# A change to a kernel

A Trainium2 kernel in raw Bass. Each change is traced through the code before it is run; then its result is given, and at the end why.

## The inputs

From the reference program:

~~~python
kernel_name = 'mk_gnn_preln_d4_gnn_r16_098c9e'
~~~

The reference program's inputs, by name, type and shape:

~~~text
x: float32 [3125, 256]
src: int32 [103125]
dst: int32 [103125]
edge_weight: float32 [103125]
L0_gnn_W1: float32 [256, 256]
L0_gnn_W2: float32 [256, 256]
L0_gnn_b: float32 [256]
L1_gnn_W: float32 [256, 256]
L1_gnn_b: float32 [256]
L1_gnn_W1: float32 [256, 256]
L1_gnn_b1: float32 [256]
L1_gnn_W2: float32 [256, 256]
L1_gnn_b2: float32 [256]
L2_gnn_W0: float32 [256, 256]
L2_gnn_b0: float32 [256]
L2_gnn_W1: float32 [256, 256]
L2_gnn_b1: float32 [256]
L2_gnn_gamma: float32 [256]
L2_gnn_beta: float32 [256]
L3_gnn_W: float32 [256, 256]
L3_gnn_attn_l: float32 [4, 64]
L3_gnn_attn_r: float32 [4, 64]
~~~

## The kernel

This version passes the check below. Parts that the changes do not touch are left out, as marked.

~~~python
import concourse.bass as bass
from concourse import mybir
import math
from contextlib import ExitStack
F32 = mybir.dt.float32
I32 = mybir.dt.int32
BF16 = mybir.dt.bfloat16
F32R = mybir.dt.float32r
ALU = mybir.AluOpType
ACT = mybir.ActivationFunctionType
AX = mybir.AxisListType
P = 128
N = 3125
D = 256
NT = -(-N // P)
NP = NT * P
# ... lines 17 to 22 left out
G = 26
# ... lines 24 to 26 left out
NGS = -(-EC // GS)
# ... lines 28 to 37 left out
CELLS = NP * NP
# ... lines 39 to 42 left out
H = 4
HD = D // H
FW = HD + 1
def skewed(eng, n, main, late=None, begun=False):
# ... lines 47 to 60 left out
def overlapped(eng, step):
    assert NT % 2
    m = NT // 2
    step((0, 0, 0), None)
    with eng.Fori(0, m - 3) as i:
        step((2 * i + 1, 1, i), (2 * i, 0))
        step((2 * i + 2, 0, i + 1), (2 * i + 1, 1))
    step((NT - 6, 1, m - 3), (NT - 7, 0))
# ... lines 69 to 76 stand in the diff
    return TURNS.get(k, k) if isinstance(k, int) else k
class Chain:
    def __init__(self, eng, sem):
        self.eng, self.sem, self.n, self.rounds = eng, sem, 0, 0
# ... lines 81 to 83 left out
    def after(self):
        self.eng.wait_ge(self.sem, self.rounds + self.n)
# ... lines 86 to 92 left out
        self.n, self.rounds = start + n * per, 0
class Shared:
    pass
def build(nc, x_in, src, dst, ew, first, firstw, iota, spot, dstg, vecs, cols, w0, w1, w2, w3, out):
    ctx = ExitStack()
    sems = {}
    def sem(name):
        if name not in sems:
            sems[name] = ctx.enter_context(nc.semaphore(name))
        return sems[name]
    with ctx:
        def sb(name, shape, dt=F32, c=ctx):
            return c.enter_context(nc.sbuf_tensor(name, shape, dt))
        table = nc.dram_tensor("table", [CELLS + EP + P * P, 2], F32)
# ... lines 107 to 111 left out
        psum = ctx.enter_context(nc.psum_tensor("psum", [P, 8, 512], F32))
        xs = sb("xs", [P, NT, D])
        hx = sb("hx", [P, NT, D + 1])
        ident = sb("ident", [P, P])
# ... lines 116 to 135 left out
        shared.first, shared.firstw = first, firstw
        shared.vecs, shared.cols, shared.w0 = vecs, cols, w0
# ... lines 138 to 140 left out
        shared.psum, shared.xs = psum, xs
        shared.hx, shared.ident, shared.rso = hx, ident, rso
# ... lines 143 to 154 left out
        aside = 2 * 2 * 4 * P
# ... lines 156 to 160 left out
def phase_edges_and_l0(nc, sem, sb, a):
    psum, xs, hx, ident, rso, dinv = a.psum, a.xs, a.hx, a.ident, a.rso, a.dinv
# ... lines 163 to 167 left out
    with ctx:
        def buf(name, shape, dt=F32):
            return sb(name, shape, dt, ctx)
# ... lines 171 to 181 left out
        tk = buf("tk", [P, 2, NT, P, 2])
# ... lines 183 to 188 left out
        ct, cb = half(0), half(1)
        wt = region[:, 2, :].rearrange("p (j s) -> p j s", j=NT)
# ... lines 191 to 198 left out
        io2, hlo, lob, hib, first, firstw = pieces(
# ... lines 200 to 217 left out
        row, ones, tile_k = buf("row", [1, 3 * NGS]), buf("ones", [1, NT]), buf("tilek", [NT, 1])
# ... lines 219 to 223 left out
        hk = buf("hk", [P, D])
# ... lines 225 to 235 left out
        g1 = buf("g1", [P, D])
# ... lines 237 to 264 left out
        def _(eng):
            rows = lambda t: t.rearrange("(p c) -> p c", p=P)
# ... lines 267 to 307 left out
                    eng.wait_ge(sem("ag"), 13 * (NT - 3) + 14)
                else:
                    eng.wait_ge(sem("wt"), k + 1)
# ... lines 311 to 331 left out
        def _(eng):
            made = [0]
# ... lines 334 to 355 left out
                    eng.wait_ge(sem("cols"), chunks)
# ... lines 357 to 374 left out
        def _(eng):
# ... lines 376 to 470 left out
                eng.sem_inc(sem("cols"), 1)
# ... lines 472 to 474 left out
            def dedupe(c):
# ... lines 476 to 513 left out
                to = slice(S0 + c * P, S0 + c * P + P)
# ... lines 515 to 518 left out
                eng.sem_inc(sem("cols"), 1)
# ... lines 520 to 535 left out
            eng.sem_inc(sem("row"), 1)
# ... lines 537 to 548 left out
            eng.sem_inc(sem("row"), 1)
# ... lines 550 to 572 left out
            def onehot(g, s, r):
                cols = lambda t: t[:, bass.ds(G * g, G)].unsqueeze(1)
                if not (isinstance(g, int) and g == 0):
                    eng.wait_ge(sem("hfree"), g)
                eng.tensor_tensor(hlo[:, s, :, :], cols(lobp).to_broadcast([P, P, G]), io2, ALU.is_equal).then_inc(sem("hot"), 1)
# ... lines 578 to 615 left out
            do(eng.memset(acc[:, :, :], 0.0))
            do(eng.tensor_reduce(a.most[:, :], valT[:, :, 0], AX.X, ALU.max))
# ... lines 618 to 625 stand in the diff
                    if n < 12:
                        part, more = acc[:, n % 2, 512 * (n // 2):512 * (n // 2) + 512], pL[:, n % 3, :]
                    else:
                        part, more = acc[:, :, 3072:NP], pL[:, 0, 0:2 * P].rearrange("p (o s) -> p o s", o=2)
                    eng.wait_ge(sem("ag"), 13 * j + n + 2)
                    eng.tensor_tensor(part, part, more, ALU.add).then_inc(sem("af"), 1)
                def folded(j, g):
                    eng.wait_ge(sem("run_t"), by_pe(j, 1))
                    eng.tensor_copy(gT, pgT).then_inc(sem("run"), 1)
                    eng.wait_ge(sem("run_t"), by_pe(j, 2))
                    eng.tensor_copy(g[:, :], pg1).then_inc(sem("run"), 1)
                def itself(w):
                    eng.tensor_tensor(w, w, ident[:, :], ALU.add).then_inc(sem("diag"), 1)
                def own(of=None):
                    j, z = of or prev
                    ch2.n, ch2.rounds = 0, j
                    eng.wait_ge(sem("g1"), j + 1)
                    at = tile_at(j)
                    ch2.do(eng.tensor_tensor(row(xs, at), row(xs, at), bc[:, 1, :], ALU.add))
                    ch2.after()
                aside = last or own_at_once
                def fill(*chunks):
# ... lines 648 to 662 stand in the diff
                    do(eng.tensor_scalar(q[:, :], pq[:, 0:D], one(rso), None, ALU.mult))
                    do(eng.tensor_scalar(msk[:, :], pq[:, D:D + 1], 0.0, None, ALU.is_gt))
                    after()
                    eng.wait_ge(sem("hk"), k + 1)
                    do(eng.tensor_tensor(ab[:, 0, :], q[:, :], hk[:, :], ALU.add))
                    after()
                    eng.tensor_tensor(ab[:, 1, :], q[:, :], hk[:, :], ALU.mult).then_inc(sem("ab"), 1)
                if aside:
                    itself(tk[:, s, at, :, 1])
                def spread_scale(g):
                    j, z = prev
                    eng.wait_ge(sem("af"), 3 + 13 * j + 2 * g + 2)
                    for c in range(2):
# ... lines 676 to 682 stand in the diff
                if prev and not aside:
                    own()
                if cur:
# ... lines 686 to 688 left out
                    do(eng.scalar_tensor_tensor(out=e2[:, :], in0=e1[:, :], scalar=0.01, in1=e1[:, :], op0=ALU.mult, op1=ALU.max))
# ... lines 690 to 696 stand in the diff
                    do(eng.reciprocal(nrm[:, 3:4], nrm[:, 2:3]))
                    after()
                    do(eng.scalar_tensor_tensor(out=row(xs, at), in0=e2[:, :], scalar=nrm[:, 3:4], in1=row(xs, at),
# ... lines 700 to 702 left out
                    do(eng.bn_stats(st1[:, :], row(xs, at)))
                    after()
                    eng.sem_inc(sem("pass"), 1)
# ... lines 706 to 712 stand in the diff
                    do(eng.tensor_tensor(ln1[:, 2:3], ln1[:, 1:2], one(dinv), ALU.mult))
                    after()
                    do(eng.scalar_tensor_tensor(out=ln1[:, 3:4], in0=mv1[:, 0:1], scalar=-1.0, in1=ln1[:, 2:3],
# ... lines 716 to 728 stand in the diff
        @block.scalar
        def _(eng):
            kf = lambda t: t.rearrange("(p c) -> p c", p=P)
            eng.dma_start(first, a.first).then_inc(sem("ld"), 16)
# ... lines 733 to 743 left out
            def windows(c):
# ... lines 745 to 749 left out
                if c > 1:
                    eng.wait_ge(sem("cols"), c)
                eng.dma_start(kb[:, s, :], cut(keyflat, KF + e)).then_inc(sem(f"base{s}"), 16)
                eng.dma_start(ewb[:, s, :], cut(a.ew, e)).then_inc(sem(f"base{s}"), 16)
                with eng.Fori(0, blocks) as b:
                    eng.wait_ge(sem(f"free{s}"), (c // 2) * blocks + b + 1)
                    for to, t, off in ((win[:, s, 0, :], keyflat, SH * b + (KF + e + 1)),
                                       (win[:, s, 1, :], keyflat, (KF + e - SH) - SH * b),
                                       (ewin[:, s, :], a.ew, SH * b + (e + 1))):
                        eng.dma_start(to[:, 0:P + SH - 1], window(t, off)).then_inc(sem(f"win{s}"), 16)
# ... lines 760 to 762 left out
                    eng.activation(ewp[:, s, 0:P + SH - 1], ewin[:, s, 0:P + SH - 1], ACT.Copy).then_inc(sem(f"inp{s}"), 1)
            def following(to, t, off):
                base = t[bass.ds(off, P)]
                reach = bass.AP(tensor=base.tensor, offset=base.offset, ap=[[S0, P], [1, S0 + SH - 1]])
                eng.dma_start(to, reach).then_inc(sem("win_o"), 16)
# ... lines 768 to 775 left out
            eng.activation(io2, io[:, :].unsqueeze(2).to_broadcast([P, P, G]), ACT.Copy).then_inc(sem("io2"), 1)
            eng.wait_ge(sem("ldx"), 32)
            aside = [hk[:, :], q[:, :], ab[:, 0, :], ab[:, 1, :]]
            for t in range(NT):
                if t > 3:
                    eng.wait_ge(sem("sum"), t - 3)
                eng.activation(aside[t % 4], xs[:, t, :], ACT.Copy, accum_out=rstd[:, t:t + 1]).then_inc(sem("sum"), 1)
            eng.wait_ge(sem("sum"), NT)
            eng.activation(mv[:, :, 0], rstd[:, :], ACT.Copy, scale=-1.0 / D).then_inc(sem("sum"), 1)
            eng.wait_ge(sem("sum"), NT + 1)
            for t in range(NT):
                if t > 3:
                    eng.wait_ge(sem("sum"), NT + 1 + t - 3)
                eng.activation(aside[t % 4], xs[:, t, :], ACT.Square, bias=mv[:, t, 0:1], accum_out=mv[:, t, 1:2]).then_inc(sem("sum"), 1)
            eng.wait_ge(sem("stat"), 1)
            eng.activation(od3[:, 0, :], od2[:, 0, :], ACT.Sqrt).then_inc(sem("stat_r"), 1)
            eng.wait_ge(sem("sum"), 2 * NT + 1)
            eng.activation(shift[:, :], mv[:, :, 1], ACT.Sqrt, bias=eps[:, :], scale=1.0 / D).then_inc(sem("stat_r"), 1)
# ... lines 794 to 796 left out
            eng.sem_inc(sem("wt"), 2)
# ... lines 798 to 800 left out
            for t in range(NT):
                eng.activation(hx[:, t, 0:D], xs[:, t, :], ACT.Relu, bias=od3[:, 1, t:t + 1], scale=od3[:, 0, t:t + 1])\
# ... lines 803 to 806 left out
            def take(k, g):
                w = min(4, NT - 4 * g)
# ... lines 809 to 841 stand in the diff
                    eng.wait_ge(sem("ct_out"), 16 * k)
                eng.activation(ct, tk[:, s, :, :, 0], ACT.Copy).then_inc(sem("ct"), 1)
                eng.wait_ge(sem("ct"), k + 3)
                eng.sem_inc(sem("pass"), 1)
                eng.dma_start(counts_t[:, :, bass.ds(at, 1), :].rearrange("j p k s -> p (j k) s"), ct).then_inc(sem("ct_out"), 16)
                eng.wait_ge(sem("abt"), k + 1)
                eng.activation(abT[:, :, :].rearrange("p c n -> p (c n)"), pab, ACT.Copy).then_inc(sem("abfree"), 1)
                if not (isinstance(k, int) and k == 0):
                    eng.wait_ge(sem("cb_out"), 16 * k)
                eng.activation(cb, cs, ACT.Copy).then_inc(sem("cb"), 1)
# ... lines 852 to 859 stand in the diff
            for g in range(3):
                take(0, g)
            overlapped(eng, step)
# ... lines 863 to 867 left out
        def _(eng):
            mm = lambda o, l, r_, st, sp: eng.matmul(o, l, r_, start=st, stop=sp, skip_group_check=True)
# ... lines 870 to 875 left out
            def opening():
# ... lines 877 to 884 left out
                def weights(m, b):
                    eng.wait_ge(sem("we_o"), 8 * b + m + 3)
                    mm(pW[:, 0:some], ident[:, :], wF[:, m % 2, 0:some], False, False).then_inc(sem("wf_o"), 1)
                begun = zeros(True, False)
                begun[1].then_inc(sem("ef_o"), 2)
                begun[2].then_inc(sem("wf_o"), 2)
# ... lines 891 to 901 left out
            def dedupe(c):
# ... lines 903 to 915 left out
                first = zeros(True, False)
# ... lines 917 to 933 left out
            eng.wait_ge(sem("row"), 1)
            eng.matmul(psum[0:NT, 3, 0:3 * NGS], ones[:, :], row[:, :], start=True, stop=True).then_inc(sem("spread"), 1)
            mm(ph, identb[:, :], zbb[:, 0:4 * NT], True, False).then_inc(sem("hfree"), 1)
            eng.wait_ge(sem("row"), 2)
            eng.transpose(needp, needf[:, :], ident[0:NT, 0:NT]).then_inc(sem("spread"), 1)
# ... lines 939 to 944 left out
            mm(ph, identb[:, :], zbb[:, 0:4 * NT], False, True).then_inc(sem("deg"), 1)
# ... lines 946 to 960 left out
            def turn_g(j, g):
                eng.wait_ge(sem("g1"), j + 1)
                for c in range(2):
                    last = eng.transpose(pgT[:, c * P:(c + 1) * P], g[:, c * P:(c + 1) * P], ident[:, :])
                last.then_inc(sem("run_t"), 1)
            def fold(j):
                eng.wait_ge(sem("run"), by_dve(j, 1))
# ... lines 968 to 974 stand in the diff
                    for g in range(7):
                        eng.wait_ge(sem("tv"), 14 + 7 * k + g + 1)
                        for j in range(4 * g, min(NT, 4 * g + 4)):
                            if isinstance(k, int) and k == 0:
                                eng.wait_ge(sem("u"), j + 1)
                            mul = mm(pq, cs[:, j, :], hx[:, j, :], j == 0, j == NT - 1)
                        if g == 0:
# ... lines 982 to 995 stand in the diff
                            mul = mm(pL[:, n % 3, :], g[:, n % 2 * P:n % 2 * P + P], of[:, 4 * (n // 2):4 * (n // 2) + 4, :], True, True)
                        else:
                            for o in range(2):
                                mul = mm(pL[:, 0, o * P:o * P + P], g[:, o * P:o * P + P], of[:, NT - 1, :], True, True)
                        mul.then_inc(sem("ag"), 1)
# ... lines 1001 to 1010 left out
                if prev and not cur:
                    turn_g(prev[0], hk)
                    for g, bank in enumerate(a.SPREAD_BANK):
                        for i in range(4):
                            eng.transpose(psum[:, bank, i * P:(i + 1) * P], dinv[:, 4 * g + i:4 * g + i + 1].to_broadcast([P, P]), ident[:, :])
                    fold(prev[0])
# ... lines 1017 to 1028 stand in the diff
                if prev:
                    gathered(range(cuts[1], cuts[2]))
                dense()
# ... lines 1032 to 1041 stand in the diff
                        turn(k + 1, 1 - s, g)
            eng.sem_inc(sem("ag"), 1)
            eng.wait_ge(sem("cols"), QB)
# ... lines 1045 to 1047 left out
            overlapped(eng, step)
def phase_l12(nc, sem, sb, a, f):
    psum, xs, hx, ident = a.psum, a.xs, a.hx, a.ident
    flat2 = lambda t: t.rearrange("p a d -> p (a d)")
    with ExitStack() as ctx:
        def buf(name, shape, dt=F32):
            return sb(name, shape, dt, ctx)
        s_ = lambda n: sem("l2_" + n)
        JC, NB, LAG = 5, 3, 3
        NQ = -(-NT // 4)
        tiles = lambda g: range(4 * g, min(NT, 4 * g + 4))
        real = lambda g: min(N, (4 * g + 4) * P) - 4 * g * P
        first = lambda g: min(4 * g, 3 * g + 4)
# ... lines 1061 to 1066 stand in the diff
        m_ = lambda n: sem("m_" + n)
        acc, wz, wo, bz, dinv = a.acc, a.wz, a.wo, a.bz, a.dinv
# ... lines 1069 to 1076 left out
        pD = lambda n, i: psum[:, 1 + 2 * (n % 2) + i, :]
        hidden_of = lambda n, m: a.zT_first[:, n, m, :] if n < 2 else zT[:, n % 2, m, 0:wide(n)]
# ... lines 1079 to 1085 stand in the diff
        yT = hx[:, :, :].rearrange("p t d -> p (t d)")[:, 0:2 * NP].rearrange("p (o s) -> p o s", o=2)
        h3 = zT[:, :, :, :].rearrange("p a b n -> p (a b n)").rearrange("p (r d) -> p r d", d=D)
# ... lines 1088 to 1103 left out
        def _(eng):
            eng.dma_start(w[:, :, :], a.w2.rearrange("(c p) o -> p c o", p=P)).then_inc(s_("par"), 16)
            eng.dma_start(b1[:, :], a.vecs[3:4, :].to_broadcast([P, D])).then_inc(s_("par"), 16)
            eng.dma_start(col[:, :], a.cols).then_inc(s_("par"), 16)
            for n in range(NQ * JC):
                g, j0 = n // JC, JC * (n % JC)
                nt = len(batch(g))
                if n >= NB:
                    eng.wait_ge(s_("sum"), n - NB + 1)
                for t, d in ((ca, a.counts_b), (cb, a.counts_t)):
                    eng.dma_start(t[n % NB][:, 0:nt, :, :].rearrange("p k j d -> p k (j d)"),
                                  d.ap()[first(g):first(g) + nt, :, j0:j0 + JC, :].rearrange("k p j d -> p k (j d)"))\
                       .then_inc(s_(f"c{n % NB}"), 16)
# ... lines 1117 to 1208 left out
        def _(eng):
            mm = lambda o, l, r_, st, sp: eng.matmul(o, l, r_, start=st, stop=sp, skip_group_check=True)
# ... lines 1211 to 1227 left out
            def turn(n, i, two):
                if n or i:
                    eng.wait_ge(m_("hT"), 2 * n + i)
                for c in range(2):
                    for q, t in enumerate(two):
                        eng.wait_ge(m_("hx"), t + 1)
                        last = eng.transpose(pA[:, (c * len(two) + q) * P:(c * len(two) + q + 1) * P], hx[:, t, c * P:(c + 1) * P], ident[:, :])
                last.then_inc(m_("T"), 1)
            def neighbour(n, i, two):
# ... lines 1237 to 1239 left out
                for q, t in enumerate(two):
                    for c in range(2):
# ... lines 1242 to 1248 stand in the diff
                for i in range(2):
                    final(n, i)
            eng.wait_ge(s_("par"), 48)
            for n in range(NM):
# ... lines 1253 to 1264 left out
                for i, two in turns:
# ... lines 1266 to 1268 left out
                    if i == 0 and n >= NM - 2:
# ... lines 1270 to 1276 stand in the diff
                    for o in range(2):
                        own_product(g, o)
                if n == 0:
                    eng.wait_ge(m_("low"), (NT + 1) // 2)
# ... lines 1281 to 1287 stand in the diff
                    for j in range(JC):
# ... lines 1289 to 1291 left out
                else:
                    for o in range(2):
                        for j in range(JC):
# ... lines 1295 to 1340 left out
        def _(eng):
# ... lines 1342 to 1349 left out
            def add(n):
                nt = len(batch(n // JC))
# ... lines 1352 to 1359 stand in the diff
                factor = pS[:, 0:wide(n)] if n > 2 else psum[:, a.SPREAD_BANK[n], :]
# ... lines 1361 to 1378 left out
            def take(n):
                for i, two in pairs_of(n):
                    eng.wait_ge(m_("NB"), 2 * n + i + 1)
# ... lines 1382 to 1385 left out
            def lower(n):
                for i, two in pairs_of(n):
                    eng.wait_ge(m_("up"), 2 * n + i + 1)
                    eng.tensor_tensor(flat2(zr[:, 1, two.start:two.stop, :]), zz[:, i, 0:len(two) * D],
                                      flat2(zr[:, 0, two.start:two.stop, :]).bitcast(F32), ALU.subtract).then_inc(m_("low"), 1)
# ... lines 1391 to 1466 left out
            def normal(n):
                eng.wait_ge(s_("sd"), n + 1)
                line(normed[n], s_("ln"))
# ... lines 1470 to 1511 left out
def counts_again(nc, sem, sb, a):
    psum, ident = a.psum, a.ident
    NG_ = -(-NT // 4)
    s_ = lambda n: sem("ca_" + n)
    with ExitStack() as ctx:
        tk = sb("ca_tk", [P, 2, NT, P, 2], F32, ctx)
        cs = sb("ca_cs", [P, 2, NT, P], F32, ctx)
        rows = a.table.ap()[0:CELLS, :].rearrange("(k p c) w -> k p (c w)", k=NT, p=P)
# ... lines 1520 to 1558 left out
def l2_exact(nc, sem, sb, a, f):
    psum, xs, hx, ident = a.psum, a.xs, a.hx, a.ident
    flat2 = lambda t: t.rearrange("p a d -> p (a d)")
    with ExitStack() as ctx:
        def buf(name, shape, dt=F32):
            return sb(name, shape, dt, ctx)
        s_ = lambda n: sem("l2x_" + n)
        JC, NB, LAG = 5, 2, 3
# ... lines 1567 to 1569 left out
        rows = lambda t: min(P, N - t * P)
        ca = buf("l2xc", [P, NB, 4, JC, P])
        cb = buf("l2xp", [P, NB, 4, JC, P, 2])
# ... lines 1573 to 1590 left out
        def _(eng):
# ... lines 1592 to 1595 left out
            for n in range(NQ * JC):
                g, j0 = n // JC, JC * (n % JC)
                nt = len(tiles(g))
# ... lines 1599 to 1655 left out
        def _(eng):
            mm = lambda o, l, r_, st, sp: eng.matmul(o, l, r_, start=st, stop=sp, skip_group_check=True)
# ... lines 1658 to 1677 left out
            for n in range(NQ * JC):
                g, j0 = n // JC, JC * (n % JC)
                cols = real(g)
# ... lines 1681 to 1690 left out
                for j in range(JC):
                    nt = len(tiles(g))
# ... lines 1693 to 1732 left out
        def _(eng):
# ... lines 1734 to 1747 left out
            def add(n):
                nt = len(tiles(n // JC))
# ... lines 1750 to 1752 left out
                eng.tensor_tensor(here, here, there, ALU.add).then_inc(s_("sum"), 1)
# ... lines 1754 to 1821 left out
            def normal(g):
                eng.wait_ge(s_("sd"), g + 2)
                line(slice(4 * g, 4 * g + len(tiles(g))))
# ... lines 1825 to 1853 left out
RANGES = [(0, 12), (12, 13)]
BLOCK = 5
PASSES = [(h, r) for h in range(H) for r in range(len(RANGES))]
# ... lines 1857 to 1884 left out
        f.sc, f.sc02, f.rr = (a.small[:, scores * n:scores * n + scores].rearrange("p (t h) -> p t h", t=NT) for n in range(3))
# ... lines 1886 to 1901 left out
    def sem(name):
        if name not in sems:
            sems[name] = ctx.enter_context(nc.semaphore(name))
        return sems[name]
# ... lines 1906 to 1914 left out
    def sem(name):
        if name not in sems:
            sems[name] = left.pop()
        return sems[name]
    return sem
def l3_fast(nc, sem, sb, a, f, out):
    psum, xs, hx, ident = a.psum, a.xs, a.hx, a.ident
    ftx, sc, edges, rr = f.ftx, f.sc, f.edges, f.rr
    rrows = nc.dram_tensor("ratio_rows", [H, NP], F32)
    s_ = lambda n: sem("l3f_" + n)
    with ExitStack() as ctx:
        def buf(name, shape, dt=F32):
            return sb(name, shape, dt, ctx)
# ... lines 1928 to 1934 stand in the diff
        oT, dT = buf("oT", [P, 2, 4 * P]), buf("dT", [P, 4 * P])
        den, rden = buf("fden", [P, MOST]), buf("frden", [P, MOST])
        low = buf("flow", [P, MOST, HD])
# ... lines 1938 to 1944 stand in the diff
            end = 3 * c + 3 if c < 3 else RANGES[r][1]
            return 3 * c * P, min(end * P, N - RANGES[r][0] * P)
        size = lambda r, c: piece(r, c)[1] - piece(r, c)[0]
        longest = lambda r, cs: max(size(r, c) for c in cs)
        rows = lambda t: min(P, N - t * P)
        FIRST_HALVES = ((0, 6), (6, RANGES[0][1]))
        ROWS_AT, TURN_AT, DIVIDE_AT, POSITIVE_AT, FINISH_AT = 6, 3, 8, 13, 16
# ... lines 1952 to 1955 left out
        def _(eng):
            def load(m):
                t0, nt = RANGES[PASSES[m // NB][1]]
                j0 = m % NB * BLOCK
                if m > NC:
                    eng.wait_ge(s_("w"), BLOCK * (m - NC) + BLOCK + 1)
                eng.dma_start(cj[:, m % NC, 0:nt, :, :].rearrange("p k j d -> p k (j d)"),
                              a.counts_b.ap()[t0:t0 + nt, :, j0:j0 + BLOCK, :].rearrange("k p j d -> p k (j d)")).then_inc(s_(f"cj{m % NC}"), 16)
            def widen(p):
                h, r = PASSES[p]
                lo, n = RANGES[r][0] * P, RANGES[r][1] * P
                eng.dma_start(rb[:, p % 2, 0:n], rrows.ap()[h:h + 1, lo:lo + n].to_broadcast([P, n])).then_inc(s_(f"rb{p % 2}"), 16)
            def store(p):
                h, r = PASSES[p]
                t0, nt = RANGES[r]
                t1 = min(NT - 1, t0 + nt)
                eng.wait_ge(s_("x"), p + 1)
                eng.dma_start(out[t0 * P:t1 * P, column(h)].rearrange("(t p) d -> p t d", p=P), xs[:, t0:t1, column(h)]).then_inc(s_("out"), 16)
                if t1 < t0 + nt:
                    eng.dma_start(out[t1 * P:N, column(h)], xs[0:N - t1 * P, t1, column(h)]).then_inc(s_("out"), 16)
            for p in range(len(PASSES)):
                for b in range(NB):
# ... lines 1978 to 1985 stand in the diff
                if p:
                    store(p - 1)
            h, (t0, nt) = PASSES[-1][0], RANGES[PASSES[-1][1]]
# ... lines 1989 to 1993 left out
            eng.dma_start(out[(NT - 1) * P:N, column(h)], xs[0:N - (NT - 1) * P, NT - 1, column(h)]).then_inc(s_("out"), 16)
            eng.wait_ge(s_("out"), 16 * (len(PASSES) + H + 1))
        @block.gpsimd
        def _(eng):
            eng.wait_ge(s_("exp"), 2)
# ... lines 1999 to 2002 left out
        def _(eng):
            eng.wait_ge(s_("z"), 1)
            eng.activation(qs[:, :, :], rr[:, :, 0:H], ACT.Exp, scale=0.8).then_inc(s_("exp"), 1)
            eng.activation(e2[:, :, :], rr[:, :, 0:H], ACT.Exp, scale=0.2).then_inc(s_("exp"), 1)
            nt = RANGES[0][1]
# ... lines 2008 to 2018 stand in the diff
                eng.wait_ge(s_("m"), NT * (LAST + 1))
                eng.wait_ge(s_("turned"), LAST)
                for bank in range(2):
                    n = longest(r, (2 * bank, 2 * bank + 1))
                    eng.activation(oT[:, bank, 0:n], acc[LAST % 2][:, bank, 0:n], ACT.Copy).then_inc(s_("oT"), 1)
                eng.wait_ge(s_("x"), LAST)
                for b, (lo, hi) in enumerate(HALVES):
                    eng.wait_ge(s_("ev"), LAST + 1 + b)
                    eng.activation(low[:, lo:hi, :], o[:, t0 + lo:t0 + hi, column(h)], ACT.Relu, scale=-1.0).then_inc(s_("low"), 1)
                    eng.wait_ge(s_("low"), LAST + 1 + b)
                    eng.activation(low[:, lo:hi, :], low[:, lo:hi, :], ACT.Exp, scale=-1.0).then_inc(s_("elu"), 1)
            for p, (h, r) in enumerate(PASSES[:LAST]):
                t0, nt = RANGES[r]
# ... lines 2032 to 2034 left out
                for bank in range(2):
                    n = longest(r, (2 * bank, 2 * bank + 1))
                    eng.activation(oT[:, bank, 0:n], acc[p % 2][:, bank, 0:n], ACT.Copy).then_inc(s_("oT"), 1)
                n = longest(r, range(4))
                eng.activation(dT[:, 0:n], sums[p % 2][:, 0:n], ACT.Copy).then_inc(s_("oT"), 1)
# ... lines 2040 to 2051 left out
                eng.activation(low[:, 0:nt, :], o[:, span(r), column(h)], ACT.Relu, scale=-1.0).then_inc(s_("low"), 1)
                eng.wait_ge(s_("low"), p + 1)
                eng.activation(low[:, 0:nt, :], low[:, 0:nt, :], ACT.Exp, scale=-1.0).then_inc(s_("elu"), 1)
            last_pass()
        @block.vector
        def _(eng):
# ... lines 2058 to 2069 left out
            def divide(p):
                t0, nt = RANGES[PASSES[p][1]]
# ... lines 2072 to 2093 left out
            for p, (h, r) in enumerate(PASSES):
                nt = RANGES[r][1]
# ... lines 2096 to 2124 left out
            t0, nt = RANGES[r]
# ... lines 2126 to 2158 left out
            finish_half(0)
            positive_half(1)
# ... lines 2161 to 2174 stand in the diff
                    eng.wait_ge(s_("oT"), 3 * p + bank + 1)
                    n = longest(r, (2 * bank, 2 * bank + 1))
                    for lo in range(0, n, P):
                        eng.transpose(acc[p % 2][0:min(P, n - lo), bank, lo:lo + P], oT[:, bank, lo:min(n, lo + P)], ident[:, :])
# ... lines 2179 to 2199 left out
            for p, (h, r) in enumerate(PASSES):
                if p > 1:
# ... lines 2202 to 2209 stand in the diff
                        eng.wait_ge(s_("ft_first"), k + 1)
# ... lines 2211 to 2227 left out
def l3_tail(nc, sem, sb, a, out):
    xs, o = a.xs, a.hx[:, :, 0:D]
    s_ = lambda n: sem("l3t_" + n)
    with ExitStack() as ctx:
# ... lines 2232 to 2250 left out
        def _(eng):
            for c, t in enumerate(parts):
                eng.wait_ge(s_("neg"), c + 1)
                eng.activation(neg[:, t, :], neg[:, t, :], ACT.Exp).then_inc(s_("elu"), 1)
# ... lines 2255 to 2262 left out
def l3_general(nc, sem, sb, a, ftx, sc, sc02, rr):
    psum, hx, ident = a.psum, a.hx, a.ident
    rows = nc.dram_tensor("rows", [2 * H, NP], F32)
    rrows = nc.dram_tensor("rrows", [2 * H, NP], F32)
    s_ = lambda n: sem("l3g_" + n)
    flat2 = lambda t: t.rearrange("p a d -> p (a d)")
    with ExitStack() as ctx:
        def buf(name, shape, dt=F32):
            return sb(name, shape, dt, ctx)
# ... lines 2272 to 2278 left out
        rsb = buf("rsb", [2 * H, NP])
        pR = psum[:, 4:6, :]
# ... lines 2281 to 2340 left out
            eng.sem_inc(s_("rr"), 1)
# ... lines 2342 to 2347 left out
    with ExitStack() as ctx:
        def buf(name, shape, dt=F32):
            return sb(name, shape, dt, ctx)
# ... lines 2351 to 2376 left out
        def _(eng):
            def head(h, u, i):
                def step(cur, prev):
                    if cur:
                        k, s, half = cur
                        eng.wait_ge(s_(f"rb{u}"), 32 * i + 32)
                        eng.wait_ge(s_("mm"), NT * h + k + (4 if isinstance(k, int) else 1))
                        eng.activation(t4[:, s, :], rb[:, u, 0, :], ACT.Identity,
                                       bias=flat2(sc[:, bass.ds(k, 1), bass.ds(h, 1)])).then_inc(s_("t1"), 1)
                    if prev:
                        k, s, half = prev
                        eng.wait_ge(s_("mx"), NT * h + k + 1)
                        eng.activation(t4[:, s, :], t4[:, s, :], ACT.Exp).then_inc(s_("ex"), 1)
# ... lines 2390 to 2392 left out
        def _(eng):
            eng.sem_inc(s_("ev"), 2)
            eng.sem_inc(s_("pm"), 2)
            def head(h, u, i):
                def step(cur, prev):
                    if cur:
                        k, s, half = cur
                        eng.wait_ge(s_("t1"), NT * h + k + 1)
                        eng.scalar_tensor_tensor(out=t4[:, s, :], in0=rb[:, u, 1, :],
                                                 scalar=flat2(sc02[:, bass.ds(k, 1), bass.ds(h, 1)]),
                                                 in1=t4[:, s, :], op0=ALU.add, op1=ALU.max).then_inc(s_("mx"), 1)
                    if prev:
                        k, s, half = prev
                        eng.wait_ge(s_("ex"), NT * h + k + 1)
                        loads = (NT - NT // 2, NT // 2)[s % 2]
                        eng.wait_ge(s_(f"cj{s % 2}"), 16 * (loads * h + half + 1))
                        eng.scalar_tensor_tensor(out=t4[:, s, :], in0=t4[:, s, :], scalar=1.0,
                                                 in1=cj[:, s % 2, :, :].rearrange("p k d -> p (k d)"),
                                                 op0=ALU.min, op1=ALU.mult).then_inc(s_("pm"), 1)
# ... lines 2412 to 2429 left out
        def _(eng):
            eng.sem_inc(s_("mm"), 4)
            def head(h, u, i):
                def step(cur, prev):
                    if cur:
                        k, s, half = cur
                        if isinstance(k, int):
                            eng.wait_ge(s_("ev"), h + 1)
                        eng.wait_ge(s_("pm"), NT * h + k + 3)
                        for d in range(NT):
                            last = eng.matmul(at_(u, d), t4[:, s, d * P:(d + 1) * P],
                                              ftx[:, bass.ds(k, 1), bass.ds(h, 1), :].rearrange("p a h d -> p (a h d)"),
                                              start=isinstance(k, int) and d % PB == 0, stop=True, skip_group_check=True)
                        last.then_inc(s_("mm"), 1)
# ... lines 2444 to 2477 left out
~~~

## The check

Each version is built for the chip and then run in the instruction-level simulator with its race detector on. The run must end, and the outputs must be finite and agree with the reference within bounds. A version can fail by a data race, a semaphore race, a deadlock, NaN or inf, wrong values, a read of memory that it has not written, or a refusal by the build. The simulator fills memory that was never written with NaN and refuses most reads of bytes that still belong to an earlier tile.

## Change 1, to the kernel above

~~~diff
--- before.py
+++ after.py
@@ -69,8 +69,8 @@
     step((NT - 5, 0, m - 2), (NT - 6, 1))
     step((NT - 4, 1, m - 2), (NT - 5, 0))
     step((NT - 3, 0, m - 1), (NT - 4, 1), own_at_once=True)
-    step((NT - 2, 1, m - 1), None, own_at_once=True)
-    step((NT - 1, 0, m), (NT - 2, 1), last=True)
+    step((NT - 2, 1, m - 1), (NT - 3, 0), begun=True, own_at_once=True)
+    step((NT - 1, 0, m), (NT - 2, 1), begun=True, last=True)
     step(None, (NT - 1, 0))
 CAUGHT_UP = 7
 def tile_at(k):
@@ -618,8 +618,8 @@
             after()
             eng.sem_inc(sem("af"), 3)
             ch2 = Chain(eng, sem("dve2"))
-            begun = ch.n
-            def step(cur, prev, last=False, own_at_once=False):
+            made = ch.n
+            def step(cur, prev, begun=False, last=False, own_at_once=False):
                 row = lambda t, k: t[:, bass.ds(k, 1), :].rearrange("p a d -> p (a d)")
                 def lift(n, of=None):
                     j, z = of or prev
@@ -648,15 +648,15 @@
                     if prev and aside:
                         for n in chunks:
                             lift(n)
-                if prev and not last:
+                if prev and not begun:
                     folded(prev[0], g1 if cur else hk)
-                if prev and cur and not last:
+                if prev and cur and not begun:
                     eng.wait_ge(sem("wt"), prev[0] + 3)
                     itself(row(wt, tile_at(prev[0])))
                 if cur:
                     k, s, r = cur
                     at = tile_at(k)
-                    ch.n, ch.rounds = begun, 13 * k
+                    ch.n, ch.rounds = made, 13 * k
                     one = lambda t: t[:, bass.ds(at, 1)]
                     eng.wait_ge(sem("q"), k + 1)
                     eng.wait_ge(sem("abfree"), k + 1)
@@ -676,7 +676,7 @@
                         eng.tensor_tensor(acc[:, c, a.group(g)], acc[:, c, a.group(g)], psum[:, a.SPREAD_BANK[g], 0:4 * P], ALU.mult)\
                            .then_inc(sem("run"), 1)
                 if prev:
-                    for n in range(CAUGHT_UP, CAUGHT_UP + 2) if last else range(5 if aside else 13):
+                    for n in range(CAUGHT_UP, CAUGHT_UP + 2) if begun else range(5 if aside else 13):
                         lift(n)
                         if not cur and n in (1, 3):
                             spread_scale(n // 2)
@@ -690,7 +690,7 @@
                     after()
                     eng.tensor_tensor_reduce(out=sq[:, :], in0=e2[:, :], in1=e2[:, :], scale=1.0, scalar=0.0,
                                              op0=ALU.mult, op1=ALU.add, accum_out=nrm[:, 0:1]).then_inc(sem("ss"), 1)
-                    fill(*((9,) if last else (5, 6)))
+                    fill(*((9,) if begun else (5, 6)))
                     eng.wait_ge(sem("root"), k + 1)
                     do(eng.tensor_scalar(nrm[:, 2:3], nrm[:, 1:2], 1e-12, None, ALU.max))
                     after()
@@ -706,7 +706,7 @@
                     do(eng.bn_aggr(mv1[:, :], st1[:, :]))
                     after()
                     eng.sem_inc(sem("var1"), 1)
-                    fill(*((10,) if last else (7, 8)))
+                    fill(*((10,) if begun else (7, 8)))
                     eng.wait_ge(sem("sd1"), k + 1)
                     do(eng.reciprocal(ln1[:, 1:2], ln1[:, 0:1]))
                     after()
@@ -716,13 +716,13 @@
                                                 op0=ALU.mult, op1=ALU.mult))
                     after()
                     eng.sem_inc(sem("ln1"), 1)
-                    fill(*((11, 12) if last else (9, 10, 11, 12)))
-                    assert ch.n == begun + 13, ch.n - begun
-                if prev and own_at_once:
-                    own()
+                    fill(*((11, 12) if begun else (9, 10, 11, 12)))
+                    assert ch.n == made + 13, ch.n - made
                 if own_at_once:
-                    folded(k, g1 if s else hk)
-                    for n in range(CAUGHT_UP if s else 13):
+                    if not begun:
+                        own()
+                    folded(k, g1)
+                    for n in range(CAUGHT_UP):
                         lift(n, (k, s))
                     own((k, s))
             overlapped(eng, step)
@@ -809,33 +809,33 @@
                 eng.wait_ge(sem("tc"), 7 * k + g + 1)
                 eng.activation(cs[:, 4 * g:4 * g + w, :].rearrange("p j d -> p (j d)"), pC[:, g % 3, 0:w * P], ACT.Copy)\
                    .then_inc(sem("tv"), 1)
-            def normal(k, to):
+            def normal(k, to, after_the_gather=0):
                 eng.wait_ge(sem("ss"), k + 1)
                 eng.activation(nrm[:, 1:2], nrm[:, 0:1], ACT.Sqrt).then_inc(sem("root"), 1)
                 eng.wait_ge(sem("var1"), k + 1)
                 eng.activation(ln1[:, 0:1], mv1[:, 1:2], ACT.Sqrt, bias=eps[:, :]).then_inc(sem("sd1"), 1)
                 eng.wait_ge(sem("ln1"), k + 1)
                 eng.sem_inc(sem("pass"), 1)
+                if after_the_gather:
+                    eng.wait_ge(sem("ag"), after_the_gather)
                 eng.activation(to[:, :], xs[:, bass.ds(tile_at(k), 1), :].rearrange("p a d -> p (a d)"), ACT.Relu,
                                bias=ln1[:, 3:4], scale=ln1[:, 2:3]).then_inc(sem("g1"), 1)
-            def step(cur, prev, last=False, own_at_once=False):
+            def step(cur, prev, begun=False, last=False, own_at_once=False):
                 if not cur:
                     return
                 k, s, r = cur
                 at = tile_at(k)
                 one = lambda t: t[:, bass.ds(at, 1)]
-                if prev and not last:
+                if prev and not begun:
                     normal(prev[0], g1)
                 take(k, 3)
                 take(k, 4)
-                if prev and not last:
+                if prev and not begun:
                     eng.wait_ge(sem("ag"), 13 * prev[0] + 1)
                     eng.activation(wt, tk[:, prev[1], :, :, 1], ACT.Copy).then_inc(sem("wt"), 1)
                 take(k, 5)
                 take(k, 6)
                 eng.wait_ge(sem("ab"), k + 2)
-                if own_at_once and s:
-                    eng.wait_ge(sem("ag"), 13 * k + 1)
                 eng.activation(hk[:, :], xs[:, bass.ds(at, 1), :].rearrange("p a d -> p (a d)"), ACT.Relu,
                                bias=one(shift), scale=one(rstd)).then_inc(sem("hk"), 1)
                 if not (isinstance(k, int) and k == 0):
@@ -852,8 +852,10 @@
                 eng.wait_ge(sem("cb"), k + 1)
                 eng.sem_inc(sem("pass"), 1)
                 eng.dma_start(counts_b[bass.ds(at, 1), :, :, :].rearrange("a p j d -> (a p) j d"), cb).then_inc(sem("cb_out"), 16)
-                if last or own_at_once:
-                    normal(k, g1 if s else hk)
+                if last:
+                    normal(k, hk)
+                if own_at_once:
+                    normal(k, g1, after_the_gather=13 * k + 1)
                 if not last:
                     for g in range(3):
                         take(k + 1, g)
@@ -968,7 +970,7 @@
                 for c in range(2):
                     last = mm(pg1, gT[:, c * P:(c + 1) * P], wz[:, c, :], c == 0, c == 1)
                 last.then_inc(sem("run_t"), 1)
-            def step(cur, prev, last=False, own_at_once=False):
+            def step(cur, prev, begun=False, last=False, own_at_once=False):
                 if cur:
                     k, s, r = cur
                     eng.wait_ge(sem("ab"), k + 1)
@@ -982,14 +984,14 @@
                             eng.wait_ge(sem(f"tk{s}1"), 16 * r + 16)
                         if g + 3 < 7:
                             turn(k, s, g + 3)
-                        if prev and not last and g == 2:
+                        if prev and not begun and g == 2:
                             turn_g(prev[0], g1)
-                        if prev and not last and g == 4:
+                        if prev and not begun and g == 4:
                             fold(prev[0])
                     mul.then_inc(sem("q"), 1)
                 def gathered(chunks, tile=None):
                     j, z = tile or prev
-                    of, g = (wt, g1) if cur and not (tile or last) else (tk[:, z, :, :, 1], g1 if z else hk)
+                    of, g = (wt if cur and not (tile or begun) else tk[:, z, :, :, 1]), (g1 if cur else hk)
                     for n in chunks:
                         eng.wait_ge(sem("af"), 13 * j + max(n + 1, 3))
                         if n < 12:
@@ -1017,12 +1019,12 @@
                 def ready(j):
                     eng.wait_ge(sem("run"), by_dve(j, 2))
                     eng.wait_ge(sem("diag"), j + 1)
-                if prev and not last:
+                if prev and not begun:
                     ready(prev[0])
                 if not cur:
                     gathered(range(13))
                     return
-                cuts = (CAUGHT_UP, CAUGHT_UP + 1, CAUGHT_UP + 2, 13) if last else (0, 3, 5, 13)
+                cuts = (CAUGHT_UP, CAUGHT_UP + 1, CAUGHT_UP + 2, 13) if begun else (0, 3, 5, 13)
                 if prev:
                     gathered(range(cuts[0], cuts[1]))
                 turn_ab()
@@ -1032,10 +1034,10 @@
                 if prev:
                     gathered(range(cuts[2], cuts[3]))
                 if own_at_once:
-                    turn_g(k, g1 if s else hk)
+                    turn_g(k, g1)
                     fold(k)
                     ready(k)
-                    gathered(range(CAUGHT_UP if s else 13), (k, s))
+                    gathered(range(CAUGHT_UP), (k, s))
                 if not last:
                     eng.wait_ge(sem(f"tk{1 - s}0"), 16 * (r + s) + 16)
                     for g in range(3):
@@ -1061,6 +1063,7 @@
         batch = lambda g: range(first(g), first(g + 1))
         filled = lambda g: slice(first(g) * P, min(N, first(g + 1) * P))
         assert first(NQ) == NT
+        width = lambda g: min(len(batch(g)) * P, -(-(N - first(g) * P) // 8) * 8)
         normed = [slice(0, 2), slice(2, 4)] + [slice(4 * g, min(NT, 4 * g + 4)) for g in range(1, NQ)]
         group_of = lambda t: t // 2 if t < 4 else t // 4 + 1
         rows = lambda t: min(P, N - t * P)
@@ -1079,7 +1082,7 @@
         more = buf("l2m", [P, NB, 2, 4, JC, P], BF16)
         ca = [more[:, n, 0, :, :, :] for n in range(NB)]
         cb = [more[:, n, 1, :, :, :] for n in range(NB)]
-        both = buf("l2both", [P, 2, 4, JC, P], F32R)
+        both = buf("l2both", [P, 2, JC, 4 * P], F32R)
         zr = buf("l2z", [P, 2, NT, D], F32R)
         zz = buf("l2zz", [P, 2, 2 * D])
         hT = acc
@@ -1242,7 +1245,7 @@
                         last = mm(pz[:, i, q * D:(q + 1) * D], hT[:, c, t * P:(t + 1) * P], w[:, 2 + c, :], c == 0, c == 1)
                 last.then_inc(m_("NB"), 1)
             def own_product(g, o):
-                cols = len(batch(g)) * P
+                cols = width(g)
                 for c in range(2):
                     mm(pY[g % 2][:, o, 0:cols], w[:, c, o * P:(o + 1) * P], hT[:, c, first(g) * P:first(g) * P + cols], c == 0, False)
             for n in range(2):
@@ -1270,7 +1273,7 @@
                         own_product(n - NM + 2, 1)
             for n in range(NQ * JC):
                 g, j0 = n // JC, JC * (n % JC)
-                cols = len(batch(g)) * P
+                cols = width(g)
                 out = pY[g % 2]
                 if n % JC == 0 and g > 1:
                     eng.wait_ge(s_("y"), 2 * (g - 1))
@@ -1281,7 +1284,7 @@
                 eng.wait_ge(s_("sum"), n + 1)
                 def block_row(j, o):
                     for i in range(2):
-                        last = mm(out[:, o, 0:cols], zr[:, i, j0 + j, o * P:(o + 1) * P], both[:, n % 2, 0:len(batch(g)), j, :],
+                        last = mm(out[:, o, 0:cols], zr[:, i, j0 + j, o * P:(o + 1) * P], both[:, n % 2, j, 0:cols],
                                   False, j0 + j == NT - 1 and i == 1)
                     return last
                 if n < NQ * JC - 1:
@@ -1352,8 +1355,8 @@
                 eng.wait_ge(s_(f"c{n % NB}"), 32 * (n // NB + 1))
                 if n > 1:
                     eng.wait_ge(s_("used"), n - 1)
-                all_of = lambda t: t[:, 0:nt, :, :].rearrange("p k j d -> p (k j d)")
-                eng.tensor_tensor(all_of(both[:, n % 2, :, :, :]), all_of(ca[n % NB]), all_of(cb[n % NB]), ALU.add).then_inc(s_("sum"), 1)
+                eng.tensor_tensor(both[:, n % 2, :, 0:nt * P].rearrange("p j (k d) -> p k j d", d=P),
+                                  ca[n % NB][:, 0:nt, :, :], cb[n % NB][:, 0:nt, :, :], ALU.add).then_inc(s_("sum"), 1)
             def scale(n):
                 if n > 2:
                     eng.wait_ge(m_("S"), n - 2)
@@ -1928,7 +1931,7 @@
         NW, NC, FIRST = 4, 2, 3
         MOST, QUARTER, NB = 13, P // 4, NT // BLOCK
         qs, e2, ng = buf("l3q", [P, NT, H]), buf("l3e2", [P, NT, H]), buf("l3ng", [P, H])
-        rsb = buf("ratio_sb", [H, NP])
+        rx, rsb = buf("ratio_x", [P, H, NT]), buf("ratio_sb", [H * NT, P])
         rb = buf("ratio", [P, 2, MOST * P])
         wgt = buf("wgt", [P, NW, MOST * P])
         cj = buf("fcj", [P, NC, MOST, BLOCK, P], BF16)
@@ -1938,7 +1941,7 @@
         o = hx[:, :, 0:D]
         acc = [psum[:, 3 * b:3 * b + 2, :] for b in range(2)]
         sums = [psum[:, 3 * b + 2, :] for b in range(2)]
-        pR = psum[:, 6:8, :]
+        pR = psum[:, 6, 0:P]
         column = lambda h: slice(HD * h, HD * h + HD)
         span = lambda r: slice(RANGES[r][0], RANGES[r][0] + RANGES[r][1])
         def piece(r, c):
@@ -1978,8 +1981,8 @@
                     if p or b:
                         load(NB * p + b)
                     if p == 0 and b == NB - 2:
-                        eng.wait_ge(s_("rows"), 7)
-                        eng.dma_start(rrows.ap(), rsb[:, :]).then_inc(s_("rr_out"), 16)
+                        eng.wait_ge(s_("rows"), 1)
+                        eng.dma_start(rrows.ap().rearrange("h (t p) -> (h t) p", p=P), rsb[:, :]).then_inc(s_("rr_out"), 16)
                         eng.wait_ge(s_("rr_out"), 16)
                     if p + 1 < len(PASSES) and b == NB - 2:
                         widen(p + 1)
@@ -2008,11 +2011,9 @@
             for lo, hi in FIRST_HALVES:
                 eng.activation(rb[:, 0, lo * P:hi * P], psum[:, 0:3, :].rearrange("p b n -> p (b n)")[:, lo * P:hi * P], ACT.Exp,
                                bias=ng[:, 0:1], scale=-0.8).then_inc(s_("rbp"), 1)
-            eng.activation(rr[:, :, H:2 * H], rr[:, :, H:2 * H], ACT.Exp, scale=-0.8).then_inc(s_("exp"), 1)
-            for g in range(7):
-                w = min(4, NT - 4 * g) * P
-                eng.wait_ge(s_("rowed"), g + 1)
-                eng.activation(rsb[:, 4 * g * P:4 * g * P + w], pR[0:H, g % 2, 0:w], ACT.Copy).then_inc(s_("rows"), 1)
+            eng.activation(rx[:, :, :].rearrange("p h t -> p t h"), rr[:, :, H:2 * H], ACT.Exp, scale=-0.8).then_inc(s_("exp"), 1)
+            eng.wait_ge(s_("rowed"), 1)
+            eng.activation(rsb[:, :], pR[0:H * NT, :], ACT.Copy).then_inc(s_("rows"), 1)
             def last_pass():
                 h, r = PASSES[LAST]
                 t0, nt = RANGES[r]
@@ -2161,14 +2162,9 @@
             finish_half(1)
         @block.tensor
         def _(eng):
-            def row(g):
-                if g == 0:
-                    eng.wait_ge(s_("exp"), 3)
-                if g > 1:
-                    eng.wait_ge(s_("rows"), g - 1)
-                for t in range(4 * g, min(NT, 4 * g + 4)):
-                    last = eng.transpose(pR[0:H, g % 2, (t - 4 * g) * P:(t - 4 * g + 1) * P], rr[:, t, H:2 * H], ident[:, :])
-                last.then_inc(s_("rowed"), 1)
+            def all_rows():
+                eng.wait_ge(s_("exp"), 3)
+                eng.transpose(pR[0:H * NT, :], rx[:, :, :].rearrange("p h t -> p (h t)"), ident[:, :]).then_inc(s_("rowed"), 1)
             def turn(p):
                 r = PASSES[p][1]
                 for bank in range(2):
@@ -2202,8 +2198,8 @@
                     eng.wait_ge(s_("ev"), p - 1)
                 for k in range(NT):
                     n = NT * p + k
-                    if p == 0 and ROWS_AT <= k < ROWS_AT + 7:
-                        row(k - ROWS_AT)
+                    if p == 0 and k == ROWS_AT:
+                        all_rows()
                     if p and k == TURN_AT:
                         turn(p - 1)
                     if p == 0 and k < FIRST:
~~~

### Trace

1. The hunks in order.
 - `overlapped`: step 23 gets prev (22,0) and `begun=True`; step 24 gets `begun=True`.
 - Vector step: renames `begun` to `made`, and keys lifts, fills, `folded` and `own` on `begun`. It touches `g1`, `acc`, `pL`, `af`, `run`, `dve2`.
 - Scalar step: `normal` gains a wait on `ag`; the wait before `hk` goes; tile 22 is normalised into `g1` instead of `hk`.
 - Tensor step: `gathered` chooses `wt`/`tk` and `g1`/`hk`, with `cuts` by `begun`; seven chunks of tile 22 are gathered early instead of thirteen.
 - `phase_l12`: adds `width`, lays `both` out as `[P,2,JC,4*P]`, and trims matmul columns.
 - `l3_fast`: adds `rx`, reshapes `rsb` to `[100,128]`, makes `pR` one bank, one transpose, `rows`/`rowed` count to 1, and the DMA into `rrows` is reshaped.

2. Sizes: N = 3125, NT = 25, m = 12. The tail is step 21 (slot 1), 22 (slot 0, prev 21, own), 23 (slot 1, prev 22, begun, own), 24 (slot 0, prev 23, begun, last), then (None, 24).

3. Vector lifts must give every tile chunks 0..12 once, in order.
 - Step 22 lifts tile 21: `range(5)`, then fills 5,6, 7,8 and 9..12. It then runs `own()` for 21, `folded(22, g1)`, lifts 0..6 of tile 22, and `own((22,0))`.
 - Step 23 lifts 7,8 of 22, fills 9, 10 and 11,12, skips `own()` by `if not begun`, folds 23 and lifts 0..6.
 - Step 24 lifts 7..12 of 23. The final step lifts 0..12 of 24 and runs `own()`.
 `af` thus keeps 3+13j+n+1 after chunk (j,n), and `dve2` rounds go 21, 22, 23, 24.

4. Tensor gathers: step 22 uses `wt` and `g1` for tile 21 with cuts 0,3,5,13, then chunks 0..6 of tile 22 from `tk[:,0]` and `g1`. Step 23 uses cuts 7,8,9,13 with `tk[:, z, :, :, 1]`, z = 0, and `g1`. After it `ag` is 1+13*23 = 300. Vector lift (22,7) waits 13*22+9 = 295 = 1+286+8, which chunk 7 gives. Chunk 7 waits `af` 286+8 = 294; lift (22,4) leaves 3+286+5 = 294. So three `pL` slots stay safe across the step boundary.

5. Could the load of tile 24 into slot 0 overwrite tile 22, still being gathered in step 23? The loader line is `eng.wait_ge(sem("ag"), 13 * (NT - 3) + 14)` = 300, exactly the end of tile 22's gather. Its condition is left out, but the other branch, `wt` at k+1, fits loading tile k, since it means tile k-2 has been copied. Tensor reaches 300 before the end of step 23, where it waits on `tk00`. No cycle, and slot 0 is safe.

6. Is `g1` overwritten while gathers of tile 21 read it? `normal(22, g1, after_the_gather=13*k+1)` waits 287 = 1+13*22, all of tiles 0..21. In step 23 it waits 300, all of tile 22. Matmuls complete in program order, as the Trainium skill's page on TensorE states, so the count covers `turn_g` reads too. The Vector write in `folded` comes after `run_t`, which comes after those gathers. Could this wait hang? Scalar posts `root` and `sd1` before it; Vector's fills 9..12 follow `ln1` without needing Scalar's next output; of the lifts, Tensor's gather 9..12 needs only 6..9. It drains.

7. The removed wait before writing `hk` in step 23 protected tile 22's gather from `hk`. `folded(k, g1)`, `turn_g(k, g1)` and the `g1 if cur else hk` selection take that reader away. The remaining reader is Vector's `ab`, guarded by `eng.wait_ge(sem("ab"), k + 2)`. In step 24 `normal(k, hk)` follows `ss`, which is after Vector's `hk` reads. The final step uses `hk` because `cur` is None. Closed.

8. `wt` and `diag`: `begun` steps skip the copy to `wt` and `itself(wt)`, but `itself(tk[...])` runs in 22, 23 and 24. `diag` reaches 22 (21 via `wt`), then 23, 24 and 25. `ready(22)` waits 23. Tile 21's `wt` count is 2+22 = 24, matching `prev[0] + 3` = 24.

9. Whether unprinted lines use the old name `begun` in the Vector step cannot be seen. Printed uses are all renamed, and `overlapped` is called in print by three engines, each with the new signature.

10. `width`: `first` gives 0,4,8,12,16,19,22,25. Batch 6 is 3 tiles; N-2816 = 309, rounded to 312. Earlier groups keep 512 or 384. `own_product` starts and `block_row` accumulates over the same 312 columns. The evacuation is left out, but `filled` ends at `min(N, ...)`, so its span for group 6 is 309, below 312. `hT[:, c, 2816:3128]` lies inside NP = 3200.

11. `both`: output `p k j d` has strides 128, 512, 1, shape [P,nt,5,128], equal to `ca` and `cb`. Vector tensor_tensor takes three 3-D patterns, as the Trainium skill's page on DVE scalar operands names them; three free dims fit. The reader `both[:, n % 2, j, 0:cols]` reads position k*128+d, written for k < nt; 312 < 384. The last trip, n = 34, uses slot 0 and j0 = 20, ending at NT-1. Reuse still waits `used` n-1. The buffer's size is unchanged.

12. Ratio rows: rx[p,h,t] = exp(-0.8*rr[p,t,H+h]). The transpose reads 128 partitions by 100 columns and writes `pR[0:100, 0:128]`, fp32, one bank, with a full 128 identity. Row h*25+t reaches `rsb`, then `rrows` viewed as `(h t) p`; 25*128 = 3200 so h and t merge. Thus rrows[h, 128t+p] is right and `widen` reads it by head as before.

13. Waits: `exp` reaches 3 after `rx` is written, `all_rows` waits 3, Scalar waits `rowed` 1, sync waits `rows` 1 and then `rr_out` 16 before `widen`. Printed waits for 7 and for g-1 are gone with their increments. Does Tensor at k = 6 need anything behind Scalar's `rowed` wait? The former block also made Scalar wait there from k = 6 to 12; now Scalar is released sooner, so every earlier dependency is already met at k = 6.

14. `rr[:, :, H:2*H]` is no longer overwritten. Apart from the activation that writes `rx`, the printed `l3_fast` readers use `0:H` (`qs`, `e2`), and `rx` has one printed reader, `all_rows`. A hidden reader of the exponentiated columns cannot be ruled out, but none is printed. SBUF falls: 12800 bytes become 912.

15. Weighing: the riskiest new access is the late gather of tile 22 from slot 0 and `g1` during step 23. The loader's wait for 300 and Scalar's wait for 300 close it. The layouts of `both` and `rrows` map element for element. No failing step was found; only unprinted lines leave doubt. The forecast is a pass.

Verdict before the run: it passes the check (chance of passing: 88 in 100).

### Result

The version passed the check. It also gave the right result on a Trainium2 chip.

## Why change 1 passed

A near version deadlocked:

~~~text
DeadlockException: Deadlock detected!
simulate(): machine quiescent with 36 timeline(s) still parked — deadlock:
  core 0 I-315: parked on SemWait { wait: SyncWait { sync_type: semaphore, id: 120, ant_name: Some("ag"), wait_mode: sem_ge_imm, wait_value: Some(300), wait_reg: None }, receive_overhead_ns: 0 }
  core 0 I-6382: parked on SemWait { wait: SyncWait { sync_type: semaphore, id: 172, ant_name: Some("root"), wait_mode: sem_ge_imm, wait_value: Some(23), wait_reg: None }, receive_overhead_ns: 7 }
[cut]
~~~

From that version to this one:

~~~diff
--- before.py
+++ after.py
@@ -810,5 +810,5 @@
                 eng.activation(cs[:, 4 * g:4 * g + w, :].rearrange("p j d -> p (j d)"), pC[:, g % 3, 0:w * P], ACT.Copy)\
                    .then_inc(sem("tv"), 1)
-            def normal(k, to):
+            def normal(k, to, after_the_gather=0):
                 eng.wait_ge(sem("ss"), k + 1)
                 eng.activation(nrm[:, 1:2], nrm[:, 0:1], ACT.Sqrt).then_inc(sem("root"), 1)
@@ -817,4 +817,6 @@
                 eng.wait_ge(sem("ln1"), k + 1)
                 eng.sem_inc(sem("pass"), 1)
+                if after_the_gather:
+                    eng.wait_ge(sem("ag"), after_the_gather)
                 eng.activation(to[:, :], xs[:, bass.ds(tile_at(k), 1), :].rearrange("p a d -> p (a d)"), ACT.Relu,
                                bias=ln1[:, 3:4], scale=ln1[:, 2:3]).then_inc(sem("g1"), 1)
@@ -851,8 +853,8 @@
                 eng.sem_inc(sem("pass"), 1)
                 eng.dma_start(counts_b[bass.ds(at, 1), :, :, :].rearrange("a p j d -> (a p) j d"), cb).then_inc(sem("cb_out"), 16)
+                if last:
+                    normal(k, hk)
                 if own_at_once:
-                    eng.wait_ge(sem("ag"), 13 * k + 1)
-                if last or own_at_once:
-                    normal(k, hk if last else g1)
+                    normal(k, g1, after_the_gather=13 * k + 1)
                 if not last:
                     for g in range(3):
~~~

The easiest place to break is tile 22. It is now normalised into `g1` while Tensor may still be gathering tile 21 from `g1`. Scalar must wait for that gather, and the place of the wait decides between overwrite and deadlock.

`normal(k, g1, after_the_gather=13*k + 1)` waits for `ag` 287 after `root` and `sd1` are posted and `ln1` is met, just before the `ACT.Relu` that writes `g1`. By then Vector has made lifts 0 to 8 of tile 21. Its `fill(...(9, 10, 11, 12))` needs no further Scalar post, so the gather can finish.

The near version put `eng.wait_ge(sem("ag"), 13 * k + 1)` ahead of `normal`. Vector, parked on `root` 23 (k = 22), had made only lifts 0 to 6. Tensor's chunk 10 needs `af` 13*21 + 11 = 284, but lift 6 leaves 3 + 273 + 7 = 283. So `ag` stops at 1 + 273 + 10 = 284, Scalar waits for 287 before posting `root`, and the ring closes.

The message prints the `root` 23 wait. Its `ag` 300 wait is likely the loader's `13 * (NT - 3) + 14`, a bystander. The rule, that a wait must not precede a post its own condition needs, comes from the code; the message confirms the stall.

The trace in hindsight. The forecast was right. Step 6 decided it: it named the `ag` 287 wait and noted that `root` and `sd1` are posted first. One phrase there is too wide: "Vector's fills 9..12 follow ln1" is true of step 22, but in step 23 `fill(9)` precedes the `root` wait, `fill(10)` the `sd1` wait, and only 11 and 12 follow `ln1`. Step 3 has that order right, and the conclusion stands.

Step 5 inferred the loader's left-out condition. Steps 9, 10 and 14 left open unprinted uses of `begun`, the evacuation span and hidden readers of the `rr` columns; the pass shows that none of them fails this check.

To carry over. When a wait for a reader is moved or added on one engine, list what that engine posts after it, and check that the awaited count can be reached without those posts; here the wait belongs directly before the overwriting instruction.
